# A change to a kernel

A Trainium2 kernel in raw Bass. Each change is traced through the code before it is run; then its result is given, and at the end why.

## The inputs

The reference program's inputs, by name, type and shape:

~~~text
L0_attn_hidden_states: float32 [32, 256, 128]
L0_attn_x_proj_mu: float32 [128]
L0_attn_xl_w1: float32 [32, 128]
L0_attn_xl_w2: float32 [160, 32]
L0_attn_xl_b2: float32 [160]
L0_attn_x_out_w: float32 [128, 160]
L0_attn_x_bias: float32 [5, 128]
L0_attn_r_w: float32 [64, 128]
L0_attn_w_w1: float32 [64, 128]
L0_attn_w_w2: float32 [64, 64]
L0_attn_w_b: float32 [64]
L0_attn_k_w: float32 [64, 128]
L0_attn_v_w: float32 [128, 128]
L0_attn_g_w: float32 [128, 128]
L0_attn_bonus: float32 [4, 16]
L0_attn_gn_weight: float32 [128]
L0_attn_gn_bias: float32 [128]
L0_attn_o_w: float32 [128, 128]
L0_ffn_router_w: float32 [128, 16]
L0_ffn_expert_bias: float32 [16]
L0_ffn_shared_w1: float32 [1, 128, 512]
L0_ffn_shared_b1: float32 [1, 512]
L0_ffn_shared_w2: float32 [1, 512, 128]
L0_ffn_shared_b2: float32 [1, 128]
L0_ffn_routed_w1: float32 [16, 128, 512]
L0_ffn_routed_b1: float32 [16, 512]
L0_ffn_routed_w2: float32 [16, 512, 128]
L0_ffn_routed_b2: float32 [16, 128]
~~~

## The kernel

This version passes the check below. Parts that the changes do not touch are left out, as marked.

~~~python
import numpy as np
import concourse.bass as bass
from concourse import mybir
from contextlib import ExitStack
SEQS, T, C = 32, 256, 128
NH, DK, DV = 4, 16, 32
HK, HV = NH * DK, NH * DV
RANK, NMIX = 32, 5
GATE = 64
N = SEQS * T
EXPERTS, TOPK, HIDDEN = 16, 2, 512
HC = HIDDEN // 128
EPS = 1e-5
UB = 2
UT = UB * T
UNITS = SEQS // UB
TILES = UT // 128
L = 32
NC = T // L
HALVES = [1, 2, 4, 8, 16]
ST = 256
SUB = ST // 128
RING = 8
W_RING = 4
ETILES = N * TOPK // ST + EXPERTS
CAP = N + ST
ROW = C + 4
AT_W, AT_DEST = C, C + 1
TRASH = N * TOPK
MIX_R, MIX_W, MIX_K, MIX_V, MIX_G = range(NMIX)
MIX_ORDER = [MIX_W, MIX_R, MIX_K, MIX_V, MIX_G]
MIX_BANK = {MIX_W: 0, MIX_R: 1, MIX_K: 1, MIX_V: 0, MIX_G: 0}
COLS = (["x_mu", "xl_b2a", "xl_b2b"] + [f"x_bias{n}" for n in range(NMIX)] + ["w_b", "bonus", "gn_w", "gn_b"]
        + [f"head{h}" for h in range(NH)] + [f"shared_b1_{c}" for c in range(HC)])
COL = {n: i for i, n in enumerate(COLS)}
MATS = {"xl_w1": (C, RANK), "xl_w2": (RANK, RANK * NMIX), "x_out_a": (128, C), "x_out_b": (RANK, C),
        "r_w": (C, HK), "k_w": (C, HK), "w_w1": (C, GATE), "w_w2": (GATE, HK), "v_w": (C, HV), "g_w": (C, HV),
        "o_w": (HV, C), "ident": (128, 128), "head_mean": (128, 128), "diag": (128, L),
        "before": (128, 128), "ones": (128, 128), "router_w": (C, EXPERTS), "expert_bias": (128, EXPERTS),
        "expert_no": (128, EXPERTS), "region": (128, EXPERTS), "token_no": (128, TILES * TOPK),
        "tile_no": (1, ETILES), "shared_b2": (128, C), "shared_w1": (C, HIDDEN), "shared_w2": (128, HIDDEN)}
MAT_AT, MAT_COLS = {}, 0
for _n, (_r, _c) in MATS.items():
    MAT_AT[_n] = MAT_COLS
    MAT_COLS += _c
def build(nc, hidden, mats_dram, cols_dram, masks_dram, w1_dram, w2_dram, b2_dram, out):
    f32, u32, i32 = mybir.dt.float32, mybir.dt.uint32, mybir.dt.int32
    ALU, ACT, AX = mybir.AluOpType, mybir.ActivationFunctionType, mybir.AxisListType
    hid_v = hidden.rearrange("b t c -> (b t) c").rearrange("(n p) c -> p n c", p=128)
    out_v = out.rearrange("b t c -> (b t) c").rearrange("(n p) c -> p n c", p=128)
    rows_dram = nc.dram_tensor("dispatched_rows", (EXPERTS * CAP + ST, ROW), f32).ap()
    back_dram = nc.dram_tensor("expert_results", (N * TOPK, C), f32).ap()
    back_v = back_dram.rearrange("(n p k) c -> p n (k c)", p=128, k=TOPK)
    ctx = ExitStack()
    with ctx:
        def sb(name, shape, dt=f32):
            return ctx.enter_context(nc.sbuf_tensor(name, shape, dt))
        def pb(name, shape, dt=f32):
            return ctx.enter_context(nc.psum_tensor(name, shape, dt))
        sems = {}
        def sem(name):
            if name not in sems:
                sems[name] = ctx.enter_context(nc.semaphore(name))
            return sems[name]
        mats = sb("mats", [128, MAT_COLS])
        cols = sb("cols", [128, len(COLS)])
        masks = sb("masks", [128, len(HALVES), L], u32)
        head_bonus = sb("head_bonus", [128, NH])
        def mat(name):
            r, c = MATS[name]
            return mats[0:r, MAT_AT[name]:MAT_AT[name] + c]
        def col(name, rows=128):
            return cols[0:rows, COL[name]:COL[name] + 1]
        def two(name, shape, dt=f32):
            return [sb(f"{name}_{i}", shape, dt) for i in range(2)]
        h_tok = sb("h_tok", [128, TILES, C])
        hT = sb("hT", [128, UB, T + 1])
        delta = sb("delta", [128, UB, T])
        x_lerp = sb("x_lerp", [128, UB, T])
        adapt0 = sb("adapt0", [RANK, UT])
        adapt1a = sb("adapt1a", [128, UT])
        adapt1b = sb("adapt1b", [RANK, UT])
        mixed = two("mixed", [128, UB, T])
        decay_hid = sb("decay_hid", [GATE, UT])
        exp_w = sb("exp_w", [128, T])
        R1 = two("R1", [128, UB, T])
        K1, tot1 = two("K1", [128, T]), two("tot1", [128, T])
        v_feat = sb("v_feat", [128, UT])
        v_tok = two("v_tok", [128, UB * NC, DV])
        v_block = sb("v_block", [128, UB * NC, NH, DV])
        gate = two("gate", [128, UT])
        lv = ["1", "2", "4", "8", "16", "32"]
        Rl = {m: sb("R" + m, [128, UB, T]) for m in lv[1:]}
        Kl = {m: sb("K" + m, [128, T]) for m in lv[1:]}
        tot = {m: sb("tot" + m, [128, T // int(m)]) for m in lv[1:]}
        r_fac = {m: sb("r_fac" + m, [128, T // (2 * int(m)), 2]) for m in lv[:-1]}
        k_fac = {m: sb("k_fac" + m, [128, T // (2 * int(m)), 2]) for m in lv[:-1]}
        k_heads = two("k_heads", [128, NC, NH, L])
        pair = sb("pair", [128, UB, NC * L])
        k_tok = sb("k_tok", [128, NC, 128])
        chunk_decay = sb("chunk_decay", [128, DV, NC])
        state = sb("state", [128, DV, NC])
        state_heads = sb("state_heads", [128, NC, NH, DV])
        o_sb = two("o_sb", [128, UT])
        h_res = sb("h_res", [128, TILES, C])
        norm_work = sb("norm_work", [128, 4, UT])
        o_cent, o_std, o_aff, o_gated = (norm_work[:, i, :] for i in range(4))
        o_norm, o_sq = o_cent, o_std
# ... lines 109 to 115 left out
        rows = [two(f"rows{k}", [128, TILES, ROW]) for k in range(TOPK)]
        x1T = sb("x1T", [128, UT])
        logits = sb("logits", [128, TILES, EXPERTS])
        top_val = sb("top_val", [128, TILES, 8])
# ... lines 120 to 132 left out
        dest = sb("dest", [128, TILES, TOPK])
        hid = sb("hid", [128, HC, UT])
        base_out = sb("base_out", [128, UNITS * TILES, C])
        w2_sb = sb("w2_sb", [128, EXPERTS, HC, C])
# ... lines 137 to 161 left out
        BACK_RING = 4
# ... lines 163 to 169 left out
        psP = [pb(f"psP{i}", [128, 512]) for i in range(2)]
# ... lines 171 to 175 left out
        flat = lambda t: t.rearrange("p a b -> p (a b)")
        unflat = lambda t: t.rearrange("p (b t) -> p b t", b=UB)
        lay = lambda t: t.rearrange("p (c s) -> p c s", s=L)
        FIRST_LOOPED, END_LOOPED = 3, UNITS - 3
        class At:
            def __init__(self, off, regs=None):
                self.off, self.regs = off, regs
                self.par = (off + (FIRST_LOOPED if regs else 0)) % 2
            def to(self, d):
                return At(self.off + d, self.regs)
            def count(self, d):
                n = self.off + d
                return n if self.regs is None else self.regs[n]
            @property
            def index(self):
                return self.count(0)
        def done(eng, name, u):
            eng.wait_ge(sem(name), u.count(1))
        def before(eng, name, u, back=1):
            if u.regs is None and u.off + 1 - back < 1:
                return
            eng.wait_ge(sem(name), u.count(1 - back))
        def pipeline(eng, body):
            n = lambda u: At(u) if 0 <= u < UNITS else None
            for u in range(-2, FIRST_LOOPED):
                body(n(u + 2), n(u + 1), n(u), n(u - 1))
            with eng.Fori(FIRST_LOOPED, END_LOOPED, 2) as u:
                regs = {0: u}
                for d in range(-3, 6):
                    if d:
                        regs[d] = eng.snap(u + d)
                for p in range(2):
                    a = At(p, regs)
                    body(a.to(2), a.to(1), a, a.to(-1))
            for u in range(END_LOOPED, UNITS + 1):
                body(n(u + 2), n(u + 1), n(u), n(u - 1))
        block = ctx.enter_context(nc.Block())
        @block.sync
        def _(sp):
# ... lines 215 to 218 left out
            def load_h(u):
                sp.wait_ge(sem("h_turned"), u + 1)
                sp.dma_start(h_tok[:, :, :], hid_v[:, bass.ds(u * TILES, TILES), :]).then_inc(sem("h_in"), 16)
            def load_res(u):
                sp.wait_ge(sem("h_res_used"), u + 1)
                sp.dma_start(h_res[:, :, :], hid_v[:, bass.ds(u * TILES, TILES), :]).then_inc(sem("h_res_in"), 16)
# ... lines 225 to 245 left out
            def load_w1(j, i):
                for t in range(2):
                    if not (isinstance(j, int) and j < W_RING):
                        sp.wait_ge(sem("e_hid"), j + (t + 1 - W_RING))
                    sp.nop(nofuse=True)
                    e = sp.value_load(tile_ei[0:1, bass.ds(j + t, 1)], min_val=0, max_val=EXPERTS - 1)
                    sp.dma_start(w1b[(i + t) % W_RING], w1_dram[bass.ds(e, 1), :, :].rearrange("e p n -> (e p) n")).then_inc(sem(f"e_w1_in{i // 2 % 2}"), 16)
            def load_rows(j, i):
                if not (isinstance(j, int) and j < RING):
                    sp.wait_ge(sem(f"e_back{i // 2}"), (j - i) * (2 * SUB * 16 // RING))
                for t in range(2):
                    sp.nop(nofuse=True)
                    r = sp.value_load(tile_ri[0:1, bass.ds(j + t, 1)], min_val=0, max_val=EXPERTS * CAP)
                    sp.dma_start(row_in[i + t], rows_dram[bass.ds(r, ST), :].rearrange("(s p) c -> p s c", p=128)).then_inc(sem(f"e_rows_in{i // 2}"), 16)
# ... lines 260 to 269 left out
            for q in range(RING // 2):
                sp.wait_ge(sem(f"e_back{q}"), ETILES // RING * 2 * SUB * 16)
            def load_back(u, i):
                sp.dma_start(back[i], back_v[:, bass.ds(u * TILES, TILES), :]).then_inc(sem(f"back_in{i}"), 16)
            for u in range(BACK_RING):
                load_back(u, u)
            with sp.Fori(1, UNITS // BACK_RING) as ring:
                for i in range(BACK_RING):
                    u = sp.snap(ring * BACK_RING + i)
                    sp.wait_ge(sem("f_sum"), u + (1 - BACK_RING))
                    sp.nop(nofuse=True)
                    load_back(u, i)
        @block.tensor
        def _(pe):
            mm = nc.tensor.matmul
            pe.wait_ge(sem("weights"), 48)
            def by_seq(ps, w, x):
                pe.nop(nofuse=True)
                for b in range(UB):
                    i = mm(ps[64 * b:64 * b + 64, 0:T], w, x[:, b, :], start=True, stop=True)
                return i
            def mix(u, n):
                if n < 4:
                    w, a = mat("x_out_a")[32 * n:32 * n + 32, :], adapt1a[32 * n:32 * n + 32, :]
                else:
                    w, a = mat("x_out_b"), adapt1b[:, :]
                kw = {"tile_position": (96, 0)} if n == 3 else {}
                mm(psP[MIX_BANK[n]][:, :], w, a, start=True, stop=True, **kw).then_inc(sem(f"mix_ps{n}"))
            def a_turn(u):
                pe.wait_ge(sem("h_in"), u.count(1) * 16)
                before(pe, "gate", u)
                for j in range(TILES):
                    last = nc.tensor.transpose(psP[0][:, j * 128:(j + 1) * 128], h_tok[:, j, :], mat("ident"))
                last.then_inc(sem("h_turned"))
            def a_adapt0(u):
                before(pe, "v_feat", u)
                done(pe, "x_lerp", u)
                mm(psP[1][0:RANK, :], mat("xl_w1"), flat(x_lerp), start=True, stop=True).then_inc(sem("adapt0_ps"))
            def a_adapt1(u):
                done(pe, "adapt0", u)
                mm(psP[0][:, :], mat("xl_w2")[:, 0:128], adapt0[:, :], start=True, stop=True)
                mm(psP[1][0:RANK, :], mat("xl_w2")[:, 128:160], adapt0[:, :], start=True, stop=True).then_inc(sem("adapt1_ps"))
            def a_mix_w_r(u):
                done(pe, "adapt1", u)
                mix(u, MIX_W)
                mix(u, MIX_R)
            def a_decay_hid(u):
                done(pe, f"mixed{MIX_W}", u)
                mm(psP[0][0:GATE, :], mat("w_w1"), flat(mixed[0]), start=True, stop=True).then_inc(sem("decay_hid_ps"))
            def a_mix_k(u):
                done(pe, f"mixed{MIX_R}", u)
                mix(u, MIX_K)
            def a_r(u):
                done(pe, "decay_hid", u)
                by_seq(psP[0], mat("r_w"), mixed[1]).then_inc(sem("r_ps"))
            def a_w(u):
                done(pe, f"mixed{MIX_K}", u)
                by_seq(psP[1], mat("w_w2"), unflat(decay_hid[:, :])).then_inc(sem("w_ps"))
            def a_mix_v(u):
                done(pe, "r_done", u)
                mix(u, MIX_V)
            def a_k(u):
                done(pe, "exp_w", u)
                by_seq(psP[1], mat("k_w"), mixed[0]).then_inc(sem("k_ps"))
            def a_mix_g(u):
                done(pe, f"mixed{MIX_V}", u)
                mix(u, MIX_G)
            def a_v(u):
                done(pe, "k_done", u)
                mm(psP[1][:, :], mat("v_w"), flat(mixed[1]), start=True, stop=True).then_inc(sem("v_ps"))
            def a_g(u):
                done(pe, f"mixed{MIX_G}", u)
                mm(psP[0][:, :], mat("g_w"), flat(mixed[0]), start=True, stop=True).then_inc(sem("g_ps"))
            def b_level(u, j):
                m = lv[max(j - 1, 0)]
                R = R1[u.par] if m == "1" else Rl[m]
                done(pe, f"k_heads{j}", u)
                if j >= 2:
                    done(pe, f"r{m}", u)
                    done(pe, f"pair{j - 2}", u)
                else:
                    done(pe, "r_done", u)
                    before(pe, f"pair{4 + j}", u)
                for c in range(NC):
                    last = mm(unflat(psL[j % 2])[:, :, c * L:(c + 1) * L], k_heads[j % 2][:, c, :, :].rearrange("p h s -> p (h s)"),
                              R[:, :, c * L:(c + 1) * L], start=True, stop=True)
                last.then_inc(sem(f"level_ps{j}"))
            def b_k_tok(u):
                done(pe, "k_heads6", u)
                before(pe, "state", u)
                for c in range(NC):
                    last = nc.tensor.transpose(psT[:, c // 4, (c % 4) * 128:(c % 4 + 1) * 128],
                                               k_heads[0][:, c, :, :].rearrange("p h s -> p (h s)"), mat("ident"))
                last.then_inc(sem("k_tok_ps"))
            def b_kv(u):
                done(pe, "k_tok", u)
                done(pe, "v_tok", u)
                kv = psT[:, 0, 0:DV * NC].rearrange("p (v c) -> p v c", c=NC)
                for b in range(UB):
                    for c in range(NC):
                        last = mm(kv[64 * b:64 * b + 64, :, c], k_tok[:, c, 64 * b:64 * b + 64], v_tok[u.par][:, b * NC + c, :],
                                  start=True, stop=True)
                last.then_inc(sem("kv_ps"))
            def b_o(u, c_unit):
# ... lines 374 to 376 left out
                if c_unit is not None:
                    done(pe, "base_out", c_unit)
                else:
                    before(pe, "o_sb", u)
                for c in range(NC):
                    o = unflat(O0)[:, :, c * L:(c + 1) * L]
                    if c:
                        mm(o, state_heads[:, c, :, :].rearrange("p h v -> p (h v)"), Rl["32"][:, :, c * L:(c + 1) * L],
                           start=True, stop=False)
                    for b in range(UB):
                        last = mm(o[:, b, :], v_block[:, b * NC + c, :, :].rearrange("p h v -> p (h v)"), pair[:, b, c * L:(c + 1) * L],
                                  start=(c == 0), stop=(c == 0 or b == UB - 1))
                last.then_inc(sem("o_ps"))
            def c_mean(u):
                done(pe, "o_sb", u)
                mm(O0, mat("head_mean"), o_sb[u.par][:, :], start=True, stop=True).then_inc(sem("mean_ps"))
            def c_var(u):
                done(pe, "o_sq", u)
                mm(O1, mat("head_mean"), o_sq, start=True, stop=True).then_inc(sem("var_ps"))
            def c_attn(u):
                done(pe, "o_gated", u)
                for j in range(TILES):
                    last = mm(O0[:, j * 128:(j + 1) * 128], o_gated[:, j * 128:(j + 1) * 128], mat("o_w"), start=True, stop=True)
                last.then_inc(sem("attn_ps"))
            def c_turn(u):
                done(pe, "x1", u)
                for j in range(TILES):
                    last = nc.tensor.transpose(O1[:, j * 128:(j + 1) * 128], rows[0][u.par][:, j, 0:C], mat("ident"))
                last.then_inc(sem("x1T_ps"))
            def c_logits(u):
                done(pe, "x1T", u)
                for j in range(TILES):
                    last = mm(O0[:, j * EXPERTS:(j + 1) * EXPERTS], x1T[:, j * 128:(j + 1) * 128], mat("router_w"), start=True, stop=True)
                last.then_inc(sem("logits_ps"))
            def c_place(u):
                done(pe, "seen", u)
                ps = O0[:, 64:64 + TILES * EXPERTS]
                mm(ps, mat("before"), either[:, :, :].rearrange("p n e -> p (n e)"), start=True, stop=False)
                mm(ps, mat("ones"), seen[:, 0:TILES, :].rearrange("p n e -> p (n e)"), start=False, stop=True).then_inc(sem("place_ps"))
            def c_up(u, c):
                if c == 0:
                    done(pe, "x1T", u)
                elif c == 1:
                    done(pe, "place", u)
                else:
                    done(pe, f"hid{c - 2}", u)
                mm(O1 if c % 2 == 0 else O0, mat("shared_w1")[:, c * 128:(c + 1) * 128], x1T[:, :], start=True, stop=True).then_inc(sem(f"hid_ps{c}"))
            def c_down(u):
                for c in range(HC):
                    done(pe, f"hid{c}", u)
                for j in range(TILES):
                    for c in range(HC):
                        last = mm(O0[:, j * 128:(j + 1) * 128], hid[:, c, j * 128:(j + 1) * 128],
                                  mat("shared_w2")[:, c * 128:(c + 1) * 128], start=(c == 0), stop=(c == HC - 1))
                last.then_inc(sem("down_ps"))
# ... lines 432 to 466 left out
            pe.wait_ge(sem("base_out"), UNITS)
            pe.nop(nofuse=True)
            mm(O0[0:32, 0:EXPERTS], mat("ones")[:, 0:32], seen[:, TILES, :], start=True, stop=True).then_inc(sem("counts_ps"))
            pe.wait_ge(sem("expert_weights"), 32)
            pe.wait_ge(sem("tile_table"), 1)
            up_ps = lambda p: psB[:, 2 * p:2 * p + 2, :]
            def e_turn(j, i):
                pe.wait_ge(sem(f"e_rows_in{i // 2}"), (j - i) * (32 // RING) + 32)
                for s in range(SUB):
                    last = nc.tensor.transpose(psP[i % 2][:, s * 128:(s + 1) * 128], row_in[i][:, s, 0:C], mat("ident"))
                last.then_inc(sem("e_turn_ps"))
            def e_up(j, i):
                p = i % 2
                pe.wait_ge(sem(f"e_w1_in{i // 2 % 2}"), (j - i % W_RING) * (32 // W_RING) + 32)
                pe.wait_ge(sem("e_xT"), j + 1)
                for c in range(HC):
                    last = mm(up_ps(p)[:, c // 2, (c % 2) * ST:(c % 2 + 1) * ST], w1b[i % W_RING][:, c * 128:(c + 1) * 128], xTe[p],
                              start=True, stop=True)
                last.then_inc(sem("e_up_ps"))
            def e_down(j, i):
                p = i % 2
                pe.wait_ge(sem("e_hid"), j + 1)
                e = pe.value_load(tile_ei[0:1, bass.ds(j, 1)], min_val=0, max_val=EXPERTS - 1)
                for s in range(SUB):
                    for c in range(HC):
                        last = mm(psO[:, p, s * 128:(s + 1) * 128], hide[p][:, c, s * 128:(s + 1) * 128],
                                  w2_sb[:, bass.ds(e, 1), c, :].rearrange("p e c -> p (e c)"), start=(c == 0), stop=(c == HC - 1))
                last.then_inc(sem("e_down_ps"))
            e_turn(0, 0)
            e_turn(1, 1)
            e_up(0, 0)
            with pe.Fori(0, ETILES // RING - 1) as ring:
                for i in range(RING):
                    e_turn(pe.snap(ring * RING + (i + 2)), (i + 2) % RING)
                    e_up(pe.snap(ring * RING + (i + 1)), (i + 1) % RING)
                    e_down(pe.snap(ring * RING + i), i)
            for j in range(ETILES - RING, ETILES):
                if j + 2 < ETILES:
                    e_turn(j + 2, (j + 2) % RING)
                if j + 1 < ETILES:
                    e_up(j + 1, (j + 1) % RING)
                e_down(j, j % RING)
        @block.scalar
        def _(act):
            A = nc.scalar.activation
            act.wait_ge(sem("weights"), 48)
            act.wait_ge(sem("head_bonus"), 1)
            act.wait_ge(sem("zeroed"), 1)
            def a_adapt0(u):
                done(act, "adapt0_ps", u)
                A(adapt0[:, :], psP[1][0:RANK, :], ACT.Tanh).then_inc(sem("adapt0"))
            def a_adapt1(u):
                done(act, "adapt1_ps", u)
                A(adapt1a[:, :], psP[0][:, :], ACT.Tanh, bias=col("xl_b2a"))
                A(adapt1b[:, :], psP[1][0:RANK, :], ACT.Tanh, bias=col("xl_b2b", RANK)).then_inc(sem("adapt1"))
            def a_decay_hid(u):
                done(act, "decay_hid_ps", u)
                A(decay_hid[:, :], psP[0][0:GATE, :], ACT.Tanh).then_inc(sem("decay_hid"))
            def a_r(u):
                done(act, "r_ps", u)
                before(act, "level_ps1", u, 2)
                for b in range(UB):
                    last = A(R1[u.par][64 * b:64 * b + 64, b, :], psP[0][64 * b:64 * b + 64, 0:T], ACT.Copy)
                last.then_inc(sem("r_done"))
            def a_w(u):
                done(act, "w_ps", u)
                before(act, "decay", u)
                A(exp_w[:, :], psP[1][:, 0:T], ACT.Exp, bias=col("w_b")).then_inc(sem("exp_w"))
            def a_decay(u):
                done(act, "exp_w", u)
                before(act, "tot2", u, 2)
                A(tot1[u.par][:, :], exp_w[:, :], ACT.Exp, scale=-1.0).then_inc(sem("decay"))
            def a_k(u):
                done(act, "k_ps", u)
                before(act, "r2", u, 2)
                A(K1[u.par][:, :], psP[1][:, 0:T], ACT.Copy).then_inc(sem("k_done"))
            def a_v(u):
                done(act, "v_ps", u)
                before(act, "v_tok", u)
                A(v_feat[:, :], psP[1][:, :], ACT.Copy).then_inc(sem("v_feat"))
            def a_g(u):
                done(act, "g_ps", u)
                before(act, "o_gated", u, 2)
                A(gate[u.par][:, :], psP[0][:, :], ACT.Tanh, scale=0.5).then_inc(sem("gate_tanh"))
            def b_v_block(u):
                done(act, "v_tok", u)
                before(act, "o_ps", u)
                for h in range(NH):
                    p = slice(32 * h, 32 * h + 32)
                    last = A(v_block[p, :, h, :], v_tok[u.par][p, :, :], ACT.Copy)
                last.then_inc(sem("v_block"))
            def b_k_heads(u, j):
                m = lv[max(j - 1, 0)]
                K = K1[u.par] if m == "1" else Kl[m]
                if j >= 2:
                    done(act, f"level_ps{j - 2}", u)
                else:
                    before(act, "k_tok_ps" if j == 0 else "level_ps5", u)
                if j == 0:
                    done(act, "k_done", u)
                if j > 1:
                    done(act, f"r{m}", u)
                for h in range(NH):
                    last = A(k_heads[j % 2][:, :, h, :], lay(K[:, :]), ACT.Copy,
                             scale=head_bonus[:, h:h + 1] if j == 0 else col(f"head{h}"))
                last.then_inc(sem(f"k_heads{j}"))
            def b_k_tok(u):
                done(act, "k_tok_ps", u)
                A(k_tok[:, :, :], psT[:, :, :].rearrange("p b (c k) -> p (b c) k", k=128), ACT.Copy).then_inc(sem("k_tok"))
            def b_state_heads(u):
                done(act, "state", u)
                before(act, "o_ps", u)
                for h in range(NH):
                    last = A(state_heads[:, 1:NC, h, :], state[:, :, 0:NC - 1].rearrange("p v c -> p c v"), ACT.Copy, scale=col(f"head{h}"))
                last.then_inc(sem("state_heads"))
            def b_o(u):
                done(act, "o_ps", u)
                A(o_sb[u.par][:, :], O0, ACT.Copy).then_inc(sem("o_sb"))
            def c_sq(u):
                done(act, "o_cent", u)
                A(o_sq, o_cent, ACT.Square).then_inc(sem("o_sq"))
            def c_std(u):
                done(act, "var_ps", u)
                A(o_std, O1, ACT.Ln, bias=eps[:, 0:1]).then_inc(sem("o_log"))
                done(act, "o_log", u)
                A(o_std, o_std, ACT.Exp, scale=-0.5).then_inc(sem("o_std"))
            def c_aff(u):
                done(act, "o_norm", u)
                A(o_aff[:, :], o_norm, ACT.Identity, bias=col("gn_b"), scale=col("gn_w")).then_inc(sem("o_aff"))
            def c_x1T(u):
                done(act, "x1T_ps", u)
                A(x1T[:, :], O1, ACT.Copy).then_inc(sem("x1T"))
            def c_top_exp(u):
                done(act, "top_gap", u)
                A(top_exp[:, :], top_gap[:, :], ACT.Exp).then_inc(sem("top_exp"))
            def c_hid(u, c):
                done(act, f"hid_ps{c}", u)
                A(hid[:, c, :], O1 if c % 2 == 0 else O0, ACT.Relu, bias=col(f"shared_b1_{c}")).then_inc(sem(f"hid{c}"))
            def body(d, a, b, c):
                if a: a_adapt0(a)
# ... lines 607 to 635 left out
            def e_hid(j, i):
                p = i % 2
                act.wait_ge(sem("e_up_ps"), j + 1)
                for c in range(HC):
                    last = A(hide[p][:, c, :], psB[:, 2 * p + c // 2, (c % 2) * ST:(c % 2 + 1) * ST], ACT.Relu,
                             bias=w1b[i % W_RING][:, HIDDEN + c:HIDDEN + c + 1])
                last.then_inc(sem("e_hid"))
            def e_weigh(j, i):
                p = i % 2
                act.wait_ge(sem("e_y"), j + 1)
                for s in range(SUB):
                    last = A(yw[i][:, s, :], ye[p][:, s, :], ACT.Copy, scale=row_in[i][:, s, AT_W:AT_W + 1])
                last.then_inc(sem("e_yw"))
# ... lines 649 to 671 left out
        def _(pool):
            G = nc.gpsimd
# ... lines 674 to 698 left out
            def b_factor(u, i):
                m, m2 = lv[i], lv[i + 1]
                w = int(m)
                t_m, K, R = (tot1[u.par], K1[u.par], R1[u.par]) if w == 1 else (tot[m], Kl[m], Rl[m])
                pairs = t_m[:, :].rearrange("p (n two) -> p n two", two=2)
                blocks = lambda t: t.rearrange("p (n w) -> p n w", w=w)
                fac = lambda t: t.rearrange("p n two -> p (n two)").unsqueeze(2).broadcast_to([128, T // w, w])
                if w > 1:
                    done(pool, f"tot{m}", u)
                else:
                    done(pool, "decay", u)
                    before(pool, "chunk_decay", u)
                pool.nop(nofuse=True)
                G.tensor_copy(r_fac[m][:, :, 1], pairs[:, :, 0])
                G.tensor_copy(k_fac[m][:, :, 0], pairs[:, :, 1])
                G.tensor_tensor(tot[m2][:, :], pairs[:, :, 0], pairs[:, :, 1], ALU.mult).then_inc(sem(f"tot{m2}"))
                if w == 1:
                    done(pool, "k_done", u)
                    done(pool, "r_done", u)
                else:
                    done(pool, f"r{m}", u)
                done(pool, f"tot{m2}", u)
                before(pool, f"k_heads{i + 2}", u)
                G.tensor_tensor(blocks(Kl[m2][:, :]), blocks(K[:, :]), fac(k_fac[m][:, :, :]), ALU.mult)
                before(pool, f"level_ps{i + 2}" if m2 != "32" else "o_ps", u)
                both = lambda t: t.rearrange("p b (n w) -> p b n w", w=w)
                G.tensor_tensor(both(Rl[m2][:, :, :]), both(R[:, :, :]),
                                fac(r_fac[m][:, :, :]).unsqueeze(1).broadcast_to([128, UB, T // w, w]), ALU.mult).then_inc(sem(f"r{m2}"))
            def b_chunk_decay(u):
                done(pool, "tot32", u)
                before(pool, "state", u)
                pool.nop(nofuse=True)
                G.tensor_copy(chunk_decay[:, :, 1:NC],
                              tot["32"][:, 1:NC].unsqueeze(1).broadcast_to([128, DV, NC - 1])).then_inc(sem("chunk_decay"))
            def c_rstd(u):
                done(pool, "moments", u)
                pool.nop(nofuse=True)
                G.tensor_scalar(z_std[:, :], moments[:, :, 1], EPS, None, ALU.add).then_inc(sem("var_eps"))
                done(pool, "var_eps", u)
                G.tensor_tensor(z_rstd[:, :], z_std[:, :], minus_half[:, :], ALU.pow).then_inc(sem("z_rstd"))
            def c_rows(u):
                done(pool, "x1", u)
                pool.nop(nofuse=True)
                G.tensor_copy(rows[1][u.par][:, :, 0:C], rows[0][u.par][:, :, 0:C]).then_inc(sem("rows1"))
                G.tensor_tensor(base_out[:, bass.ds(u.index * TILES, TILES), :], rows[0][u.par][:, :, 0:C], mat("shared_b2").unsqueeze(1).broadcast_to([128, TILES, C]),
                                ALU.add).then_inc(sem("x1_b2"))
            def c_scatter(u):
                done(pool, "slots", u)
                done(pool, "rows1", u)
                pool.nop(nofuse=True)
                for j in range(TILES):
                    for k in range(TOPK):
                        G.indirect_dma_start(rows_dram[:, :], bass.IndirectOffsetOnAxis(slot[u.par][:, j, k:k + 1], 0),
                                             rows[k][u.par][:, j, :], None).then_inc(sem(f"scattered{u.par}"), 16)
            def body(d, a, b, c):
                if b: b_factor(b, 0)
                if b: b_factor(b, 1)
                if b: b_factor(b, 2)
                if c: c_rstd(c)
                if b: b_factor(b, 3)
                if c: c_rows(c)
                if b: b_factor(b, 4)
                if b: b_chunk_decay(b)
                if c: c_scatter(c)
            pipeline(pool, body)
            with pool.Fori(0, ETILES // RING) as ring:
                for i in range(RING):
                    pool.wait_ge(sem("e_yw"), ring * RING + (i + 1))
                    pool.nop(nofuse=True)
                    for s in range(SUB):
                        G.indirect_dma_start(back_dram[:, :], bass.IndirectOffsetOnAxis(row_in[i][:, s, AT_DEST:AT_DEST + 1].bitcast(u32), 0),
                                             yw[i][:, s, :], None, bounds_check=TRASH - 1, oob_is_err=False).then_inc(sem(f"e_back{i // 2}"), 16)
            with pool.Fori(0, UNITS // 2) as half_u:
                for p in range(2):
                    u = pool.snap(half_u * 2 + p)
                    pool.wait_ge(sem("f_moments"), u + 1)
                    pool.nop(nofuse=True)
                    G.tensor_scalar(f_shift[p][:, :], f_moments[p][:, :, 0], -1.0, None, ALU.mult)
                    G.tensor_scalar(f_var[p][:, :], f_moments[p][:, :, 1], EPS, None, ALU.add).then_inc(sem("f_var_eps"))
                    pool.wait_ge(sem("f_var_eps"), u + 1)
                    G.tensor_tensor(f_rstd[p][:, :], f_var[p][:, :], minus_half[:, :], ALU.pow).then_inc(sem("f_rstd"))
                    pool.wait_ge(sem("f_rstd"), u + 1)
                    G.tensor_tensor(f_shift[p][:, :], f_shift[p][:, :], f_rstd[p][:, :], ALU.mult).then_inc(sem("f_shift"))
        @block.vector
        def _(dve):
            V = nc.vector
            dve.wait_ge(sem("weights"), 48)
            V.tensor_scalar(head_bonus[:, :], cols[:, COL["head0"]:COL["head0"] + NH], col("bonus"), None, ALU.mult).then_inc(sem("head_bonus"))
            dve.wait_ge(sem("zeroed"), 1)
            dve.wait_ge(sem("dest0"), 1)
            def a_delta(u):
                dve.wait_ge(sem("h_turned"), u.count(2))
                before(dve, f"mixed{MIX_G}", u)
                V.tensor_copy(hT[:, :, 1:T + 1], unflat(psP[0][:, :])).then_inc(sem("hT"))
                done(dve, "hT", u)
                V.tensor_tensor(delta[:, :, :], hT[:, :, 0:T], hT[:, :, 1:T + 1], ALU.subtract).then_inc(sem("delta"))
                done(dve, "delta", u)
                before(dve, "adapt0_ps", u)
                V.scalar_tensor_tensor(x_lerp[:, :, :], delta[:, :, :], col("x_mu"), hT[:, :, 1:T + 1], ALU.mult, ALU.add).then_inc(sem("x_lerp"))
            def a_mixed(u, i):
                n = MIX_ORDER[i]
                done(dve, f"mix_ps{n}", u)
                if i >= 2:
                    done(dve, ["decay_hid_ps", "r_ps", "k_ps"][i - 2], u)
                else:
                    before(dve, ["g_ps", "v_ps"][i], u)
                V.scalar_tensor_tensor(mixed[i % 2][:, :, :], unflat(psP[MIX_BANK[n]][:, :]),
                                       col(f"x_bias{n}"), delta[:, :, :], ALU.add, ALU.mult).then_inc(sem("mixed_delta"))
                dve.wait_ge(sem("mixed_delta"), u.index * NMIX + (i + 1))
                V.tensor_tensor(mixed[i % 2][:, :, :], mixed[i % 2][:, :, :], hT[:, :, 1:T + 1], ALU.add).then_inc(sem(f"mixed{n}"))
            def a_v_tok(u):
                done(dve, "v_feat", u)
                before(dve, "kv_ps", u, 2)
                V.transpose(v_tok[u.par][:, :, :].rearrange("p n v -> p (n v)"), v_feat[:, :]).then_inc(sem("v_tok"))
            def a_gate(u):
                done(dve, "gate_tanh", u)
                V.scalar_tensor_tensor(gate[u.par][:, :], gate[u.par][:, :], 1.0, psP[0][:, :], ALU.add, ALU.mult).then_inc(sem("gate"))
            def b_pair(u, j):
                done(dve, f"level_ps{j}", u)
                ps = psL[j % 2].rearrange("p (c t) -> p c t", t=L)
                to = pair[:, :, :].rearrange("p b (c t) -> p (b c) t", t=L)
                if j == 0:
                    before(dve, "o_ps", u)
                    m = mat("diag").unsqueeze(1).broadcast_to([128, UB * NC, L])
                    V.tensor_tensor(to, ps, m, ALU.mult).then_inc(sem("pair0"))
                else:
                    m = masks[:, j - 1, :].unsqueeze(1).broadcast_to([128, UB * NC, L])
                    done(dve, f"pair{j - 1}", u)
                    dve.nop(nofuse=True)
                    V.copy_predicated(to, m, ps).then_inc(sem(f"pair{j}"))
            def b_state(u):
                done(dve, "kv_ps", u)
                done(dve, "chunk_decay", u)
                before(dve, "state_heads", u)
                V.tensor_tensor_scan(state[:, :, :].rearrange("p v c -> p (v c)"), chunk_decay[:, :, :].rearrange("p v c -> p (v c)"),
                                     psT[:, 0, 0:DV * NC], 0.0, ALU.mult, ALU.add).then_inc(sem("state"))
            def c_cent(u):
                done(dve, "mean_ps", u)
                before(dve, "o_aff", u)
                V.tensor_tensor(o_cent, o_sb[u.par][:, :], O0, ALU.subtract).then_inc(sem("o_cent"))
            def c_norm(u):
                done(dve, "o_std", u)
                V.tensor_tensor(o_norm, o_cent, o_std, ALU.mult).then_inc(sem("o_norm"))
            def c_gated(u):
                done(dve, "o_aff", u)
                before(dve, "attn_ps", u)
                V.scalar_tensor_tensor(o_gated[:, :], o_aff[:, :], 0.5, gate[u.par][:, :], ALU.mult, ALU.mult).then_inc(sem("o_gated"))
            def c_z(u):
                done(dve, "attn_ps", u)
                dve.wait_ge(sem("h_res_in"), u.count(1) * 16)
                before(dve, "x1", u)
                V.tensor_tensor(flat(z[:, :, :]), O0, flat(h_res[:, :, :]), ALU.add).then_inc(sem("h_res_used"))
                dve.wait_ge(sem("h_res_used"), u.count(2))
                for j in range(TILES):
# ... lines 853 to 859 left out
            def scattered(u, back):
                if u.regs is None and u.off + 1 - back < 1:
                    return
                dve.wait_ge(sem(f"scattered{u.par}"), u.count(-u.par) * (TILES * TOPK * 8))
            def c_x1(u):
                done(dve, "z_rstd", u)
                scattered(u, 2)
                before(dve, "rows1", u, 2)
                for j in range(TILES):
                    last = V.tensor_scalar(rows[0][u.par][:, j, 0:C], z[:, j, :], moments[:, j, 0:1], z_rstd[:, j:j + 1],
                                           ALU.subtract, ALU.mult)
                last.then_inc(sem("x1"))
            ROUTE = ["logits", "top_val", "top_idf", "chosen", "either", "seen0", "seen1", "seen2",
                     "place_of", "slot_f", "top_sum", "top_w0", "dest_out"]
            def routed(u, name):
                dve.wait_ge(sem("route_steps"), u.index * len(ROUTE) + (ROUTE.index(name) + 1))
            def c_top(u):
# ... lines 877 to 899 left out
                for j in range(TILES):
                    V.tensor_tensor(seen[:, j + 1, :], seen[:, j, :], either[:, j, :], ALU.add).then_inc(sem("route_steps" if j < TILES - 1 else "seen"))
                    if j < TILES - 1:
                        routed(u, f"seen{j}")
            def c_slots(u):
# ... lines 905 to 926 left out
                routed(u, "dest_out")
                V.tensor_scalar(dest[:, :, :], dest[:, :, :], float(TOPK * UT), None, ALU.add).then_inc(sem("slots"))
            def c_base(u):
                done(dve, "down_ps", u)
                done(dve, "x1_b2", u)
                b = base_out[:, bass.ds(u.index * TILES, TILES), :].rearrange("p n c -> p (n c)")
                V.tensor_tensor(b, O0, b, ALU.add).then_inc(sem("base_out"))
# ... lines 934 to 959 left out
            def link(ins):
                step[0] += 1
                ins.then_inc(sem("table_step"))
                dve.wait_ge(sem("table_step"), step[0])
# ... lines 964 to 987 left out
            def e_xT(j, p):
                dve.wait_ge(sem("e_turn_ps"), j + 1)
                V.tensor_copy(xTe[p], psP[p][:, 0:ST]).then_inc(sem("e_xT"))
            def e_y(j, p):
                dve.wait_ge(sem("e_down_ps"), j + 1)
                e = dve.value_load(tile_ei[0:1, bass.ds(j, 1)], min_val=0, max_val=EXPERTS - 1)
                V.tensor_tensor(ye[p], psO[:, p, 0:ST].rearrange("p (s c) -> p s c", c=C),
                                b2_sb[:, bass.ds(e, 1), :].broadcast_to([128, SUB, C]), ALU.add).then_inc(sem("e_y"))
# ... lines 996 to 1004 left out
            with dve.Fori(0, UNITS // BACK_RING) as ring:
                for i in range(BACK_RING):
# ... lines 1007 to 1011 left out
                    dve.wait_ge(sem("f_sum"), u + 1)
                    dve.wait_ge(sem("f_out"), u + 1)
                    V.tensor_tensor(f_z[p], f_sum[p], base_out[:, bass.ds(u * TILES, TILES), :].rearrange("p n c -> p (n c)"),
                                    ALU.add).then_inc(sem("f_z"))
                    dve.wait_ge(sem("f_z"), u + 1)
                    for j in range(TILES):
                        last = V.bn_stats(f_stats[p][:, j, :], f_z[p][:, j * C:(j + 1) * C])
                    last.then_inc(sem("f_stats"))
                    dve.wait_ge(sem("f_stats"), u + 1)
                    dve.nop(nofuse=True)
                    for j in range(TILES):
                        last = V.bn_aggr(f_moments[p][:, j, :], f_stats[p][:, j, :])
                    last.then_inc(sem("f_moments"))
def pack(i):
    m = np.zeros((128, MAT_COLS), np.float32)
    def put(name, a):
        r, c = MATS[name]
        m[:r, MAT_AT[name]:MAT_AT[name] + c] = a
    g = lambda n: np.asarray(i["L0_attn_" + n])
    f = lambda n: np.asarray(i["L0_ffn_" + n])
    put("xl_w1", g("xl_w1").T)
    put("xl_w2", g("xl_w2").T)
    put("x_out_a", g("x_out_w").T[:128])
    put("x_out_b", g("x_out_w").T[128:])
    for n in ("r_w", "k_w", "w_w1", "w_w2", "v_w", "g_w", "o_w"):
        put(n, g(n).T)
    p = np.arange(128)
    put("ident", np.eye(128, dtype=np.float32))
    put("head_mean", (p[:, None] // DV == p[None, :] // DV).astype(np.float32) / DV)
    put("diag", (p[:, None] % L == np.arange(L)[None, :]).astype(np.float32))
    put("before", (p[:, None] < p[None, :]).astype(np.float32))
    put("ones", np.ones((128, 128), np.float32))
    put("router_w", f("router_w"))
    put("expert_bias", np.broadcast_to(f("expert_bias"), (128, EXPERTS)))
    put("expert_no", np.broadcast_to(np.arange(EXPERTS, dtype=np.float32), (128, EXPERTS)))
    put("region", np.broadcast_to(np.arange(EXPERTS, dtype=np.float32) * CAP, (128, EXPERTS)))
    n = (np.arange(TILES)[None, :, None] * 128 + p[:, None, None]) * TOPK + np.arange(TOPK)
    put("token_no", n.reshape(128, -1).astype(np.float32))
    put("tile_no", np.arange(ETILES, dtype=np.float32)[None])
    put("shared_b2", np.broadcast_to(f("shared_b2")[0], (128, C)))
    put("shared_w1", f("shared_w1")[0])
    put("shared_w2", f("shared_w2")[0].reshape(HC, 128, C).transpose(1, 0, 2).reshape(128, HIDDEN))
    c = np.zeros((128, len(COLS)), np.float32)
    def putc(name, a):
        c[:len(a), COL[name]] = a
    putc("x_mu", g("x_proj_mu"))
    putc("xl_b2a", g("xl_b2")[:128])
    putc("xl_b2b", g("xl_b2")[128:])
    for n in range(NMIX):
        putc(f"x_bias{n}", g("x_bias")[n])
    putc("w_b", np.tile(g("w_b"), UB))
    putc("bonus", np.tile(g("bonus").reshape(-1), UB))
    putc("gn_w", g("gn_weight"))
    putc("gn_b", g("gn_bias"))
    for h in range(NH):
        putc(f"head{h}", ((p % HK) // DK == h).astype(np.float32))
    for h in range(HC):
        putc(f"shared_b1_{h}", f("shared_b1")[0][h * 128:(h + 1) * 128])
    s, t = p[:, None] % L, np.arange(L)[None, :]
    masks = np.stack([((s // w) % 2 == 0) & (t // w == s // w + 1) for w in HALVES], 1).astype(np.uint32)
    b1 = f("routed_b1").reshape(EXPERTS, HC, 128).transpose(0, 2, 1)
    w1 = np.ascontiguousarray(np.concatenate([f("routed_w1"), b1], axis=2))
    w2 = np.ascontiguousarray(f("routed_w2").reshape(EXPERTS, HC, 128, C).transpose(2, 0, 1, 3))
    b2 = np.ascontiguousarray(np.broadcast_to(f("routed_b2"), (128, EXPERTS, C)))
    return {"in_mats": m, "in_cols": c, "in_masks": masks, "in_w1": w1, "in_w2": w2, "in_b2": b2}
def kernel(**inputs):
    import concourse.bacc as _bacc
    from concourse.bass_utils import run_bass_kernel_spmd as _run
    nc = _bacc.Bacc("TRN2", target_bir_lowering=False, num_devices=1)
    arrays = {"in_hidden": np.ascontiguousarray(inputs["L0_attn_hidden_states"]), **pack(inputs)}
    aps = [nc.dram_tensor(n, a.shape, mybir.dt.from_np(a.dtype), kind="ExternalInput").ap() for n, a in arrays.items()]
    out = nc.dram_tensor("out", (SEQS, T, C), mybir.dt.float32, kind="ExternalOutput").ap()
    build(nc, *aps, out)
    r = _run(nc, [arrays], core_ids=[0])
    return r.results[0]["out"]
~~~

## The check

Each version is built for the chip and then run in the instruction-level simulator with its race detector on. The run must end, and the outputs must be finite and agree with the reference within bounds. A version can fail by a data race, a semaphore race, a deadlock, NaN or inf, wrong values, a read of memory that it has not written, or a refusal by the build. The simulator fills memory that was never written with NaN and refuses most reads of bytes that still belong to an earlier tile.

## Change 1, to the kernel above

~~~diff
--- before.py
+++ after.py
@@ -33,8 +33,8 @@
 COLS = (["x_mu", "xl_b2a", "xl_b2b"] + [f"x_bias{n}" for n in range(NMIX)] + ["w_b", "bonus", "gn_w", "gn_b"]
         + [f"head{h}" for h in range(NH)] + [f"shared_b1_{c}" for c in range(HC)])
 COL = {n: i for i, n in enumerate(COLS)}
-MATS = {"xl_w1": (C, RANK), "xl_w2": (RANK, RANK * NMIX), "x_out_a": (128, C), "x_out_b": (RANK, C),
-        "r_w": (C, HK), "k_w": (C, HK), "w_w1": (C, GATE), "w_w2": (GATE, HK), "v_w": (C, HV), "g_w": (C, HV),
+MATS = {"xl_w1": (C, RANK), "xl_w2": (128, RANK * NMIX), "x_out_a": (128, C), "x_out_b": (128, C),
+        "r_w": (C, HK), "k_w": (C, HK), "w_w1": (C, GATE), "w_w2": (UB * GATE, HK), "v_w": (C, HV), "g_w": (C, HV),
         "o_w": (HV, C), "ident": (128, 128), "head_mean": (128, 128), "diag": (128, L),
         "before": (128, 128), "ones": (128, 128), "router_w": (C, EXPERTS), "expert_bias": (128, EXPERTS),
         "expert_no": (128, EXPERTS), "region": (128, EXPERTS), "token_no": (128, TILES * TOPK),
@@ -77,11 +77,11 @@
         hT = sb("hT", [128, UB, T + 1])
         delta = sb("delta", [128, UB, T])
         x_lerp = sb("x_lerp", [128, UB, T])
-        adapt0 = sb("adapt0", [RANK, UT])
+        adapt0 = sb("adapt0", [128, 128])
         adapt1a = sb("adapt1a", [128, UT])
-        adapt1b = sb("adapt1b", [RANK, UT])
+        adapt1b = sb("adapt1b", [128, 128])
         mixed = two("mixed", [128, UB, T])
-        decay_hid = sb("decay_hid", [GATE, UT])
+        decay_hid = sb("decay_hid", [UB * GATE, T])
         exp_w = sb("exp_w", [128, T])
         R1 = two("R1", [128, UB, T])
         K1, tot1 = two("K1", [128, T]), two("tot1", [128, T])
@@ -288,13 +288,20 @@
                 for b in range(UB):
                     i = mm(ps[64 * b:64 * b + 64, 0:T], w, x[:, b, :], start=True, stop=True)
                 return i
+            def ranks(g):
+                return slice(RANK * g, RANK * (g + 1))
+            def tile(g):
+                return slice(128 * g, 128 * (g + 1))
             def mix(u, n):
+                ps = psP[MIX_BANK[n]]
                 if n < 4:
-                    w, a = mat("x_out_a")[32 * n:32 * n + 32, :], adapt1a[32 * n:32 * n + 32, :]
+                    last = mm(ps[:, :], mat("x_out_a")[ranks(n), :], adapt1a[ranks(n), :], start=True, stop=True,
+                              tile_position=(RANK * n, 0))
                 else:
-                    w, a = mat("x_out_b"), adapt1b[:, :]
-                kw = {"tile_position": (96, 0)} if n == 3 else {}
-                mm(psP[MIX_BANK[n]][:, :], w, a, start=True, stop=True, **kw).then_inc(sem(f"mix_ps{n}"))
+                    for g in range(TILES):
+                        last = mm(ps[:, tile(g)], mat("x_out_b")[ranks(g), :], adapt1b[ranks(g), :], start=True, stop=True,
+                                  tile_position=(RANK * g, 0))
+                last.then_inc(sem(f"mix_ps{n}"))
             def a_turn(u):
                 pe.wait_ge(sem("h_in"), u.count(1) * 16)
                 before(pe, "gate", u)
@@ -304,18 +311,26 @@
             def a_adapt0(u):
                 before(pe, "v_feat", u)
                 done(pe, "x_lerp", u)
-                mm(psP[1][0:RANK, :], mat("xl_w1"), flat(x_lerp), start=True, stop=True).then_inc(sem("adapt0_ps"))
+                for g in range(TILES):
+                    last = mm(psP[1][ranks(g), 0:128], mat("xl_w1"), flat(x_lerp)[:, tile(g)], start=True, stop=True,
+                              tile_position=(0, RANK * g))
+                last.then_inc(sem("adapt0_ps"))
             def a_adapt1(u):
                 done(pe, "adapt0", u)
-                mm(psP[0][:, :], mat("xl_w2")[:, 0:128], adapt0[:, :], start=True, stop=True)
-                mm(psP[1][0:RANK, :], mat("xl_w2")[:, 128:160], adapt0[:, :], start=True, stop=True).then_inc(sem("adapt1_ps"))
+                for g in range(TILES):
+                    mm(psP[0][:, tile(g)], mat("xl_w2")[ranks(g), 0:128], adapt0[ranks(g), :], start=True, stop=True,
+                       tile_position=(RANK * g, 0))
+                for g in range(TILES):
+                    last = mm(psP[1][ranks(g), 0:128], mat("xl_w2")[ranks(g), 128:160], adapt0[ranks(g), :], start=True, stop=True,
+                              tile_position=(RANK * g, RANK * g))
+                last.then_inc(sem("adapt1_ps"))
             def a_mix_w_r(u):
                 done(pe, "adapt1", u)
                 mix(u, MIX_W)
                 mix(u, MIX_R)
             def a_decay_hid(u):
                 done(pe, f"mixed{MIX_W}", u)
-                mm(psP[0][0:GATE, :], mat("w_w1"), flat(mixed[0]), start=True, stop=True).then_inc(sem("decay_hid_ps"))
+                by_seq(psP[0], mat("w_w1"), mixed[0]).then_inc(sem("decay_hid_ps"))
             def a_mix_k(u):
                 done(pe, f"mixed{MIX_R}", u)
                 mix(u, MIX_K)
@@ -324,7 +339,11 @@
                 by_seq(psP[0], mat("r_w"), mixed[1]).then_inc(sem("r_ps"))
             def a_w(u):
                 done(pe, f"mixed{MIX_K}", u)
-                by_seq(psP[1], mat("w_w2"), unflat(decay_hid[:, :])).then_inc(sem("w_ps"))
+                pe.nop(nofuse=True)
+                for b in range(UB):
+                    p = slice(GATE * b, GATE * (b + 1))
+                    last = mm(psP[1][p, 0:T], mat("w_w2")[p, :], decay_hid[p, :], start=True, stop=True)
+                last.then_inc(sem("w_ps"))
             def a_mix_v(u):
                 done(pe, "r_done", u)
                 mix(u, MIX_V)
@@ -514,14 +533,14 @@
             act.wait_ge(sem("zeroed"), 1)
             def a_adapt0(u):
                 done(act, "adapt0_ps", u)
-                A(adapt0[:, :], psP[1][0:RANK, :], ACT.Tanh).then_inc(sem("adapt0"))
+                A(adapt0[:, :], psP[1][:, 0:128], ACT.Tanh).then_inc(sem("adapt0"))
             def a_adapt1(u):
                 done(act, "adapt1_ps", u)
                 A(adapt1a[:, :], psP[0][:, :], ACT.Tanh, bias=col("xl_b2a"))
-                A(adapt1b[:, :], psP[1][0:RANK, :], ACT.Tanh, bias=col("xl_b2b", RANK)).then_inc(sem("adapt1"))
+                A(adapt1b[:, :], psP[1][:, 0:128], ACT.Tanh, bias=col("xl_b2b")).then_inc(sem("adapt1"))
             def a_decay_hid(u):
                 done(act, "decay_hid_ps", u)
-                A(decay_hid[:, :], psP[0][0:GATE, :], ACT.Tanh).then_inc(sem("decay_hid"))
+                A(decay_hid[:, :], psP[0][:, 0:T], ACT.Tanh).then_inc(sem("decay_hid"))
             def a_r(u):
                 done(act, "r_ps", u)
                 before(act, "level_ps1", u, 2)
@@ -754,11 +773,11 @@
                 if b: b_factor(b, 0)
                 if b: b_factor(b, 1)
                 if b: b_factor(b, 2)
-                if c: c_rstd(c)
                 if b: b_factor(b, 3)
-                if c: c_rows(c)
                 if b: b_factor(b, 4)
                 if b: b_chunk_decay(b)
+                if c: c_rstd(c)
+                if c: c_rows(c)
                 if c: c_scatter(c)
             pipeline(pool, body)
             with pool.Fori(0, ETILES // RING) as ring:
@@ -1030,11 +1049,12 @@
     g = lambda n: np.asarray(i["L0_attn_" + n])
     f = lambda n: np.asarray(i["L0_ffn_" + n])
     put("xl_w1", g("xl_w1").T)
-    put("xl_w2", g("xl_w2").T)
+    put("xl_w2", np.tile(g("xl_w2").T, (TILES, 1)))
     put("x_out_a", g("x_out_w").T[:128])
-    put("x_out_b", g("x_out_w").T[128:])
-    for n in ("r_w", "k_w", "w_w1", "w_w2", "v_w", "g_w", "o_w"):
+    put("x_out_b", np.tile(g("x_out_w").T[128:], (TILES, 1)))
+    for n in ("r_w", "k_w", "w_w1", "v_w", "g_w", "o_w"):
         put(n, g(n).T)
+    put("w_w2", np.tile(g("w_w2").T, (UB, 1)))
     p = np.arange(128)
     put("ident", np.eye(128, dtype=np.float32))
     put("head_mean", (p[:, None] // DV == p[None, :] // DV).astype(np.float32) / DV)
@@ -1056,7 +1076,7 @@
         c[:len(a), COL[name]] = a
     putc("x_mu", g("x_proj_mu"))
     putc("xl_b2a", g("xl_b2")[:128])
-    putc("xl_b2b", g("xl_b2")[128:])
+    putc("xl_b2b", np.tile(g("xl_b2")[128:], TILES))
     for n in range(NMIX):
         putc(f"x_bias{n}", g("x_bias")[n])
     putc("w_b", np.tile(g("w_b"), UB))
~~~

### Trace

1. The diff, hunk by hunk.
- `MATS`: `xl_w2` and `x_out_b` grow from 32 to 128 rows, `w_w2` from 64 to 128. Column counts stay, so `MAT_AT` is unchanged.
- Buffers: `adapt0` and `adapt1b` become [128, 128], `decay_hid` becomes [128, 256].
- `mix`: an explicit `tile_position` for every n < 4. For n = 4 there are four matmuls with row tiles 0, 32, 64, 96 into `psP[0]`.
- `a_adapt0`: four column-tiled matmuls into `psP[1]`.
- `a_adapt1`: four row-tiled matmuls into `psP[0]`, then four into `psP[1]` with row and column tile g.
- `a_decay_hid`, `a_w`: one 64-partition half per sequence.
- ACT: reads of the new shapes, with bias `xl_b2b` over 128 rows.
- Pool `body`: `c_rstd` and `c_rows` move behind `b_factor(b, 4)` and `b_chunk_decay(b)`.
- `pack`: the weights and the bias are tiled.

2. Host shapes. TILES = 512/128 = 4. `np.tile(xl_w2.T, (4, 1))` is (128, 160), matching `RANK * NMIX` = 160. `x_out_w.T[128:]` is (32, 128), tiled to (128, 128). `w_w2.T` is (64, 64), tiled to (128, 64). `xl_b2[128:]` has 32 values, tiled to 128. Every `put` fits, and the SBUF buffers shrink: `adapt0` goes from 2048 to 512 bytes per partition.

3. `a_adapt0` values. For g = 0, partitions 0:32 of `psP[1]`, columns 0:128, hold tokens 0..127. For g = 3, partitions 96:128 hold tokens 384..511. ACT reads `psP[1][:, 0:128]`, all of it written. The four outputs are in four different quadrants with `tile_position=(0, 32g)`. `start=True` clears bits per bank × quadrant, so none touches another. The Trainium skill lets different column tiles access one bank at disjoint partitions. `before(pe, "v_feat", u)` covers the preceding ACT read of that bank. This holds.

4. `a_adapt1` values. `psP[0][:, tile(g)]` takes `xl_w2` rows 32g and `adapt0` rows 32g, so it gets the 128 tokens of group g. The second loop writes `psP[1][ranks(g), 0:128]`, the layout that `adapt1b` and its tiled bias expect. The ACT read of `psP[1]` has ended by `done(pe, "adapt0", u)`. The DVE read of `psP[0]` into `hT` precedes `x_lerp`, on which the same chain stands. The numbers are right if the writes land.

5. Can the four writes of the first loop overlap? They have K = 32, tile positions (0,0), (32,0), (64,0), (96,0), and M = 128, so each writes all four quadrants of bank `psP[0]`. Only the columns differ: 0:128, 128:256, 256:384, 384:512. The only wait is `done(pe, "adapt0", u)`, in front of g = 0. Nothing stands between g = 0 and g = 1. The Trainium skill (TensorE, packing small matmuls) gives about 4 ns between starts of matmuls in distinct row groups, so with N = 128 they run together. Their in-order completion does not keep their writes apart in time. Its PSUM page says different row tiles may not access one bank at the same time, that software must synchronise them, and that two such writes of one tiling mode into one bank × quadrant raise a collision at 4 or more fp32 columns. Disjoint columns do not help, because the unit is the bank × quadrant. Here there are 128 columns. No line closes this.

6. The second loop of `a_adapt1`: g = 0 writes quadrant 0, g = 3 writes quadrant 3, all in `psP[1]`. The row tiles differ within one bank. The quadrants are disjoint and the column tiles differ too. The strict wording on row tiles mentions only the bank; the measured collision is per bank × quadrant. This one is doubtful rather than certain. The last matmul of the first loop goes to the other bank.

7. `mix` with n = 4: `ps[:, tile(g)]` with row tiles 0, 32, 64, 96 into `psP[MIX_BANK[4]]` = `psP[0]`, all 128 partitions. This is the same form as step 5, and no wait lies between the four. For n < 4 there is one matmul. W goes from row tile 32 to bank 0 and R from row tile 0 to bank 1, so that pair never shares a bank. Before the change no adjacent unsynchronised pair with different row tiles shared a bank in the printed lines: `mix(V)` waits for `r_done`, `mix(G)` for `mixed3`.

8. `has_written` in these groups: each matmul has `start=True, stop=True` and nothing accumulates, so cleared bits cost nothing. The values would be correct apart from the collision.

9. `a_decay_hid`: `by_seq` writes partitions 0:64 and 64:128, columns 0:256, with K = 128. ACT reads `psP[0][:, 0:T]`, fully written. `a_w` reads `decay_hid[p, :]` and `w_w2[p, :]`, both based at 64b, and writes `psP[1][p]`. The row tiles differ, as do the quadrants, as in step 6. `exp_w` reads what it read before. ACT overwrites `decay_hid` for u+1 only after `decay_hid_ps` of u+1, which PE completes after `w_ps` of u.

10. WAR on `adapt0` and `adapt1b`: ACT rewrites them after `adapt0_ps` and `adapt1_ps` of u+1. PE matmuls complete in program order, so the reads of unit u have ended.

11. Pool order: does the move close a cycle? At trip u, b = u and c = u-1. `b_factor(b, 4)` waits for `o_ps` of u-1. PE's `b_o` of that unit may wait for `base_out` of its `c_unit`, presumably u-2, whose `x1_b2` Pool issued in trip u-1. `b_chunk_decay` waits for `state` of u-1. `k_done`, `r_done` and `decay` of unit u belong to stage a of trip u-1. None needs `z_rstd` or `rows1` of u-1. The bodies of the other engines are left out, so the order inside them is not settled, but no cycle appears in the printed lines. At u = 0 there is no c; at u = 16 there is no b.

12. Data order after the move: `c_x1` still waits for `z_rstd`, `c_scatter` for `rows1`, and `c_base` for `x1_b2`. No guard vanished.

13. Weighing. Arithmetic, shapes, initialisation and the Pool move hold. The fault met first is in unit 0: `a_adapt1` sends four concurrent row tiles into the same quadrants of `psP[0]` with nothing between them, and `mix(4)` repeats it. It is a PSUM bank conflict by the stated rule. The remaining doubt is whether the detector tracks row tiles within TensorE; if it does not, the version would give the right values. The forecast is a bank conflict reported as a race.

Verdict before the run: it fails with a data race (chance of passing: 42 in 100).

### Result

The version failed with a data race.

~~~text
PsumBankConflict: PSUM bank conflict (core 0): PE WRITE(psP0) and the earlier PE WRITE(psP0) both use PSUM bank 0, partitions 0-31, and nothing orders them: the earlier instruction is PE instruction #9 and engine PE is only synchronized with PE instructions through #8. PSUM collision: two Tensor Engine matmuls from different row tiles (stationary operands at SBUF partitions 0 and 32, tiling mode 32x128) write the same PSUM bank quadrant (partitions 0-127 and 0-127) without ordering. The PE array runs different row tiles of one tiling mode concurrently; on trn2 this is NRT error 1004 (PSUM_COLLISION) at 4 or more fp32 columns per matmul and silently wrong sums at 1-2 columns.
Prior Instruction I-998 :  PE Matmult wait:S[adapt0]>=1 out=[dt.float32@psP0_set:[[512, 128], [1, 128]]] in=[dt.float32@adapt0_set:[[128, 32], [1, 128]], dt.float32@mats_set+32:[[2936, 32], [1, 128]]] start_tensor_calc=True stop_tensor_calc=True tile_size=(32, 128) tile_position=(0, 0) 
Current Instruction I-999 :  PE Matmult out=[dt.float32@psP0_set+128:[[512, 128], [1, 128]]] in=[dt.float32@adapt0_set+4096:[[128, 32], [1, 128]], dt.float32@mats_set+93984:[[2936, 32], [1, 128]]] start_tensor_calc=True stop_tensor_calc=True tile_size=(32, 128) tile_position=(32, 0) 
~~~

## Trying a fix

Step 5 found this fault: I-998 and I-999 are `a_adapt1`'s first-loop matmuls for g = 0 and g = 1, row tiles 0 and 32, both writing `psP0` with no wait between. Step 7's `mix(4)` repeats it. Each next row tile must wait on its predecessor; counting on `adapt1_ps` and `mix_ps4` needs no further semaphore.

~~~diff
--- before.py
+++ after.py
@@ -300,6 +300,10 @@
                 else:
                     for g in range(TILES):
+                        if g:
+                            pe.wait_ge(sem(f"mix_ps{n}"), u.index * TILES + g)
                         last = mm(ps[:, tile(g)], mat("x_out_b")[ranks(g), :], adapt1b[ranks(g), :], start=True, stop=True,
                                   tile_position=(RANK * g, 0))
+                        if g < TILES - 1:
+                            last.then_inc(sem(f"mix_ps{n}"))
                 last.then_inc(sem(f"mix_ps{n}"))
             def a_turn(u):
@@ -319,6 +323,10 @@
                 done(pe, "adapt0", u)
                 for g in range(TILES):
-                    mm(psP[0][:, tile(g)], mat("xl_w2")[ranks(g), 0:128], adapt0[ranks(g), :], start=True, stop=True,
-                       tile_position=(RANK * g, 0))
+                    if g:
+                        pe.wait_ge(sem("adapt1_ps"), u.index * TILES + g)
+                    last = mm(psP[0][:, tile(g)], mat("xl_w2")[ranks(g), 0:128], adapt0[ranks(g), :], start=True, stop=True,
+                              tile_position=(RANK * g, 0))
+                    if g < TILES - 1:
+                        last.then_inc(sem("adapt1_ps"))
                 for g in range(TILES):
                     last = mm(psP[1][ranks(g), 0:128], mat("xl_w2")[ranks(g), 128:160], adapt0[ranks(g), :], start=True, stop=True,
@@ -536,5 +544,5 @@
                 A(adapt0[:, :], psP[1][:, 0:128], ACT.Tanh).then_inc(sem("adapt0"))
             def a_adapt1(u):
-                done(act, "adapt1_ps", u)
+                act.wait_ge(sem("adapt1_ps"), u.count(1) * TILES)
                 A(adapt1a[:, :], psP[0][:, :], ACT.Tanh, bias=col("xl_b2a"))
                 A(adapt1b[:, :], psP[1][:, 0:128], ACT.Tanh, bias=col("xl_b2b")).then_inc(sem("adapt1"))
@@ -817,5 +825,8 @@
             def a_mixed(u, i):
                 n = MIX_ORDER[i]
-                done(dve, f"mix_ps{n}", u)
+                if n == MIX_G:
+                    dve.wait_ge(sem(f"mix_ps{n}"), u.count(1) * TILES)
+                else:
+                    done(dve, f"mix_ps{n}", u)
                 if i >= 2:
                     done(dve, ["decay_hid_ps", "r_ps", "k_ps"][i - 2], u)
~~~

Each unit now adds four to `adapt1_ps` and to `mix_ps4`: three from the chain and one from the last matmul. The waits on PE ask for 4u + g, those on ACT and DVE for 4(u + 1), and the total is 64. The chain orders all writes to the shared quadrants. A waiter on either semaphore in a left-out line would wake early, which is unlikely; register arithmetic on PE and the moved Pool calls carry the remaining risk. Chance of passing: 84 in 100.

The patched version passed the check.

The run confirms that ordering the row tiles is enough for the simulator; the patched version was not run on a chip. The patch cures the fault at both sites and gives up the overlap of the four matmuls in each. "Each next row tile must wait on its predecessor" is too strong: a separate PSUM bank per row tile would also do. That no left-out line waits on `adapt1_ps` or `mix_ps4` was a guess.

## Why change 1 failed

The deciding rule is that of the Trainium skill's PSUM page: different row tiles of one tiling mode run concurrently, and software must order their writes to one bank × quadrant. Before the change, `a_adapt1` wrote `psP[0]` with one matmul and then `psP[1]` from the same row tile, and `mix` with n = 4 was one matmul. A chip would be harmed: the skill gives error 1004 at four or more fp32 columns.

The trace in hindsight. The forecast was right, by the real cause; step 5 decided it. Step 7's second site, n = 4 in `mix`, was not run to a report: the one patch mended both sites together. Step 13's doubt whether the checker tracks row tiles within one engine is settled: it does. The forms of steps 6 and 9, the second loop of `a_adapt1` in `psP[1]` and the two tiles of `a_w`, have different row tiles in disjoint quadrants. Both stay in the patched version and pass the simulator, which settles nothing about the chip. Step 11 rested on left-out bodies and a presumed `c_unit`; the Pool move also stays, so the check finds no deadlock in it.

To carry over. When a small-K matmul is split over row tiles, check for each pair that can be in flight together whether different row tiles write the same PSUM bank and quadrant without a wait between them; disjoint columns and in-order completion do not make that safe.
